# A change to a kernel

A Trainium2 kernel in Tile for eight cores. Each change is traced through the code before it is run; then its result is given, and at the end why.

## The inputs

From the reference program:

~~~python
kernel_name = 'mk_prb_d1_jaxref_r8_f93990'
~~~

The reference program's inputs, by name, type and shape, before any split over the cores:

~~~text
L0_attn_x: bfloat16 [4, 512, 128]
L0_attn_wq_lin: bfloat16 [128, 128]
L0_attn_bq_lin: bfloat16 [128]
L0_attn_wk_lin: bfloat16 [128, 128]
L0_attn_bk_lin: bfloat16 [128]
L0_attn_wv_lin: bfloat16 [128, 128]
L0_attn_bv_lin: bfloat16 [128]
L0_attn_wq_loc: bfloat16 [128, 128]
L0_attn_bq_loc: bfloat16 [128]
L0_attn_wk_loc: bfloat16 [128, 128]
L0_attn_bk_loc: bfloat16 [128]
L0_attn_wv_loc: bfloat16 [128, 128]
L0_attn_bv_loc: bfloat16 [128]
L0_attn_wo: bfloat16 [128, 128]
L0_attn_bo: bfloat16 [128]
L0_attn_wg1: bfloat16 [384, 128]
L0_attn_bg1: bfloat16 [128]
L0_attn_wg2: bfloat16 [128, 128]
L0_attn_bg2: bfloat16 [128]
L0_attn_rel_bias: bfloat16 [129, 16]
L0_attn_ln_g: bfloat16 [128]
L0_attn_ln_b: bfloat16 [128]
L0_ffn_ln_g: bfloat16 [128]
L0_ffn_ln_b: bfloat16 [128]
L0_ffn_abel_w: bfloat16 [128, 128]
L0_ffn_abel_b: bfloat16 [128]
L0_ffn_gate_w_moe: bfloat16 [128, 8]
L0_ffn_gate_b_moe: bfloat16 [8]
L0_ffn_w1: bfloat16 [8, 128, 512]
L0_ffn_b1: bfloat16 [8, 512]
L0_ffn_w2: bfloat16 [8, 512, 128]
L0_ffn_b2: bfloat16 [8, 128]
L0_ffn_gens: bfloat16 [3, 128, 128]
L0_ffn_mix_w: bfloat16 [256, 1]
L0_ffn_mix_b: bfloat16 [1]
~~~

## The kernel

This version passes the check below.

~~~python
import numpy as np
import ml_dtypes
import concourse.bass as bass
from concourse import mybir
from concourse.replica_groups import PhysicalAddress, get_dma_mask_from_physical, logical_to_physical_core_id
BF = mybir.dt.bfloat16
F32 = mybir.dt.float32
AF = mybir.ActivationFunctionType
OP = mybir.AluOpType
EPS = 1e-5
NEG = -1.0e30
NSQ = 4
DEN_LO, DEN_HI = 1e-25, 1e30
R8 = [list(range(8))]
def input_shard_spec():
    return {"L0_attn_x": (("core_a", "core_b"), None, None)}
def _consts():
    c = np.zeros((128, 256), np.float32)
    c[:, 0:128] = np.eye(128)
    c[:, 128:256] = np.eye(128)[::-1]
    d = np.zeros((128, 264), np.float32)
    d[:, 0:128] = 2.0 * np.eye(128)
    d[:, 128:256] = 0.5 * np.eye(128)
    d[:, 256:264] = 1.0
    d[0:32, 256] = 0.0
    d[96:128, 263] = 0.0
    return c.astype(ml_dtypes.bfloat16), d.astype(ml_dtypes.bfloat16)
def _consts32():
    c = np.zeros((128, 164), np.float32)
    c[:, 0:128] = np.eye(128)
    c[:, 128:144] = np.tile(np.arange(8), 2)[None, :]
    for i in range(4):
        c[:, 144 + i] = ((np.arange(128) // 8) % 4 == i) * 8.0 ** -0.5
    for i in range(16):
        c[8 * i:8 * i + 8, 148 + i] = 8.0 ** -0.5
    return c
def kernel(tc, ins, outs):
    nc = tc.nc
    A = {k[len("L0_attn_"):]: v for k, v in ins.items() if k.startswith("L0_attn_")}
    F = {k[len("L0_ffn_"):]: v for k, v in ins.items() if k.startswith("L0_ffn_")}
    out = outs[0]
    c_a, c_b = _consts()
    cba_d = nc.inline_tensor(c_a, "cba")
    cbb_d = nc.inline_tensor(c_b, "cbb")
    c32_d = nc.inline_tensor(_consts32(), "c32")
    neg_d = nc.inline_tensor(np.full((16, 126), NEG, np.float32).astype(ml_dtypes.bfloat16), "negs")
    V, S, G, PE = nc.vector, nc.scalar, nc.gpsimd, nc.tensor
    mm = PE.matmul
    pid_v = V.partition_id()
    own_v = pid_v % 2
    with (
        tc.sbuf_pool(name="sb", bufs=1) as sb,
        tc.tile_pool(name="dr", bufs=1, space=bass.MemoryType.DRAM) as dr,
        tc.psum_pool(name="pb", bufs=2) as pb,
        tc.psum_pool(name="pa", bufs=2) as pa,
        tc.psum_pool(name="pf", bufs=1) as pf,
        tc.psum_pool(name="px", bufs=1) as px,
    ):
        T = lambda shape, dt, name: sb.tile(shape, dt, name=name)
        big = lambda: pb.tile([128, 1024], F32, name="big")
        sml = lambda: pa.tile([128, 512], F32, name="sml")
        smlb = lambda: pa.tile([128, 512], BF, name="sml")
        ffb = lambda: pf.tile([128, 512], F32, name="ffb")
        ffbb = lambda: pf.tile([128, 512], BF, name="ffb")
        xpb = lambda: px.tile([128, 512], F32, name="xpb")
        xpbb = lambda: px.tile([128, 512], BF, name="xpb")
        S.preload_act_table_set("natural_log_exp_and_others")
        x_sb = T([128, 4, 128], BF, "x_sb")
        xr = A["x"][0].rearrange("(a p t) d -> p a t d", a=2, t=2)
        nc.sync.dma_start(out=x_sb[:, 0:2], in_=xr[:, 0])
        nc.scalar.dma_start(out=x_sb[:, 2:4], in_=xr[:, 1])
        tzd = dr.tile([16, 192], BF, name="tzd")
        rb = A["rel_bias"][:, :]
        nc.scalar.dma_start(out=tzd[:, 63:128], in_=bass.AP(rb.tensor, rb.offset + 96 * 16, [[1, 16], [-16, 65]]))
        tz_ap = tzd[:]
        nc.gpsimd.dma_start(out=bass.AP(tz_ap.tensor, tz_ap.offset, [[192, 16], [128, 2], [1, 63]]),
                            in_=neg_d[:, :].rearrange("h (a b) -> h a b", a=2))
        b1z = T([128, 128], BF, "b1z")
        V.memset(b1z[64:128, :], 0.0)
        wz = T([128, 512], BF, "wz")
        V.memset(wz[:], 0.0)
        hT = T([128, 576], BF, "hT")
        V.memset(hT[:, 0:32], 0.0)
        V.memset(hT[:, 544:576], 0.0)
        early = T([128, 2], BF, "early")
        V.memset(early[:, bass.ds(own_v, 1)], 0.0)
        brow = T([128, 4, 128], BF, "brow")
        one1 = T([128, 1], BF, "one1")
        onesf = T([128, 1], F32, "onesf")
        V.memset(onesf[:], 1.0)
        negone = T([128, 1], F32, "negone")
        V.memset(negone[:], -1.0)
        V.memset(one1[:], 1.0)
        V.memset(brow[:], 0.0)
        vcb = T([128, 12], BF, "vcb")
        vc = T([128, 12], F32, "vc")
        col = lambda i: vc[:, i:i + 1]
        bcol = lambda i: vcb[:, i:i + 1]
        LNG, LNB, BQL, BKL, FG, FB, BVL, BG1, BG2 = range(9)
        def vcol(i, v, eng):
            eng.dma_start(out=vcb[:, i:i + 1], in_=v[:].unsqueeze(1))
        def load(ap, shape, name, eng=nc.sync):
            t = T(shape, BF, name)
            eng.dma_start(out=t[:], in_=ap)
            return t
        ci = T([128, 256], BF, "ci")
        nc.sync.dma_start(out=ci[:], in_=cba_d[:, 0:256])
        ident, flip = ci[:, 0:128], ci[:, 128:256]
        vcol(LNG, A["ln_g"], nc.sync)
        vcol(LNB, A["ln_b"], nc.sync)
        wq_l = load(A["wq_loc"][:, :], [128, 128], "wq_l")
        wk_l = load(A["wk_loc"][:, :], [128, 128], "wk_l")
        c32 = T([128, 164], F32, "c32")
        nc.sync.dma_start(out=c32[:], in_=c32_d[:, :])
        ident32 = c32[:, 0:128]
        iota16 = c32[:, 128:144].rearrange("p (t e) -> p t e", t=2)
        vcol(BQL, A["bq_loc"], nc.gpsimd)
        vcol(BKL, A["bk_loc"], nc.gpsimd)
        vcol(FG, F["ln_g"], nc.gpsimd)
        vcol(FB, F["ln_b"], nc.gpsimd)
        nc.gpsimd.dma_start(out=b1z[0:32, :], in_=F["b1"].rearrange("e (c f) -> (e c) f", f=128))
        nc.gpsimd.dma_start(out=b1z[32:64, :], in_=F["b1"].rearrange("e (c f) -> (e c) f", f=128))
        gbb = load(F["gate_b_moe"][:].unsqueeze(0).to_broadcast([128, 8]), [128, 8], "gbb", nc.gpsimd)
        nc.gpsimd.dma_start(out=brow[0:1, 0, :], in_=A["bk_lin"][:].unsqueeze(0))
        nc.gpsimd.dma_start(out=brow[0:1, 2, :], in_=A["bq_lin"][:].unsqueeze(0))
        wv_l = load(A["wv_loc"][:, :], [128, 128], "wv_l")
        wkv = T([128, 256], BF, "wkv")
        nc.sync.dma_start(out=wkv[:, 0:128], in_=A["wk_lin"][:, :])
        gens = T([128, 3, 128], BF, "gens")
        nc.sync.dma_start(out=gens[:], in_=F["gens"].rearrange("g p d -> p g d"))
        cb2 = T([128, 264], BF, "cb2")
        nc.sync.dma_start(out=cb2[:], in_=cbb_d[:, :])
        ident2, identh = cb2[:, 0:128], cb2[:, 128:256]
        nc.sync.dma_start(out=wkv[:, 128:256], in_=A["wv_lin"][:, :])
        bvb = load(A["bv_lin"][:].unsqueeze(0).to_broadcast([128, 128]), [128, 128], "bvb")
        gw = load(F["gate_w_moe"][:, :], [128, 8], "gw")
        wq = load(A["wq_lin"][:, :], [128, 128], "wq")
        w1 = T([128, 8, 512], BF, "w1")
        for e in range(0, 8, 2):
            nc.sync.dma_start(out=w1[:, e:e + 2, :], in_=F["w1"][e:e + 2].rearrange("e p f -> p e f"))
        vcol(BVL, A["bv_loc"], nc.sync)
        vcol(BG1, A["bg1"], nc.sync)
        vcol(BG2, A["bg2"], nc.sync)
        wg1 = T([128, 3, 128], BF, "wg1")
        nc.sync.dma_start(out=wg1[:], in_=A["wg1"].rearrange("(c p) d -> p c d", p=128))
        b2 = load(F["b2"][:, :], [8, 128], "b2")
        bob = load(A["bo"][:].unsqueeze(0).to_broadcast([128, 128]), [128, 128], "bob")
        w2 = T([128, 8, 4, 128], BF, "w2")
        for e in range(0, 8, 2):
            nc.sync.dma_start(out=w2[:, e:e + 2, :, :], in_=F["w2"][e:e + 2].rearrange("e (c p) d -> p e c d", p=128))
            if e == 0:
                wg2 = load(A["wg2"][:, :], [128, 128], "wg2")
                wo = load(A["wo"][:, :], [128, 128], "wo")
                aw = load(F["abel_w"][:, :], [128, 128], "aw")
                nc.sync.dma_start(out=brow[0:1, 3, :], in_=F["abel_b"][:].unsqueeze(0))
                mwa = load(F["mix_w"][0:128, :].rearrange("a c -> c a").to_broadcast([128, 128]), [128, 128], "mwa")
                mwc = load(F["mix_w"][128:256, :], [128, 1], "mwc")
                mbb = load(F["mix_b"][:].unsqueeze(0).to_broadcast([128, 1]), [128, 1], "mbb")
        BT = T([128, 16, 64], BF, "BT")
        base_ap = tzd[:]
        nc.scalar.dma_start(out=BT[:], in_=bass.AP(base_ap.tensor, base_ap.offset, [[1, 128], [192, 16], [1, 64]]))
        E_ = mybir.EngineType
        with tc.manual_schedule(engines={E_.PE, E_.DVE, E_.Activation, E_.Pool}):
            def warm(n, N=512):
                for _ in range(n):
                    mm(pwarm[:, 0:N], lhsT=wz[:, 0:128], rhs=wz[:, 0:N], start=True, stop=True)
            pwarm = ffb()
            st = T([128, 4, 6], F32, "st")
            mv = T([128, 4, 4], F32, "mv")
            vv = T([128, 4, 2], F32, "vv")
            xh = T([128, 4, 128], BF, "xh")
            psT = smlb()
            warm(9)
            for u in range(2):
                sl = slice(2 * u, 2 * u + 2)
                for t in (2 * u, 2 * u + 1):
                    V.bn_stats(st[:, t, :], x_sb[:, t, :])
                for t in (2 * u, 2 * u + 1):
                    V.bn_aggr(mv[:, t, 0:2], st[:, t, :])
                V.tensor_scalar(vv[:, sl, 0], mv[:, sl, 1], 1.0 + EPS, EPS * EPS, OP.mult, OP.add)
                V.tensor_scalar(vv[:, sl, 1], mv[:, sl, 1], EPS, None, OP.add)
                S.activation(vv[:, sl, :], vv[:, sl, :], AF.Ln)
                S.activation(mv[:, sl, 2:4], vv[:, sl, :], AF.Exp, scale=-0.5)
            S.copy(vc[:, 0:2], vcb[:, 0:2])
            for u in range(2):
                for t in (2 * u, 2 * u + 1):
                    V.tensor_scalar(xh[:, t, :], x_sb[:, t, :], mv[:, t, 0:1], mv[:, t, 2:3], OP.subtract, OP.mult)
                    PE.transpose(psT[:, t * 128:(t + 1) * 128], xh[:, t, :], ident)
                S.activation(hT[:, 32 + 256 * u:288 + 256 * u].rearrange("d (p t) -> d t p", t=2),
                             psT[:, 256 * u:256 * u + 256].rearrange("d (t p) -> d t p", t=2),
                             AF.Identity, bias=col(LNB), scale=col(LNG))
            mvo = T([128, 2, 4], F32, "mvo")
            V.tensor_copy(mvo[:], mv[:, bass.ds(own_v * 2, 2), :])
            xo = T([128, 2, 128], BF, "xo")
            V.tensor_copy(xo[:], x_sb[:, bass.ds(own_v * 2, 2), :])
            xho = T([128, 2, 128], F32, "xho")
            pso = xpb()
            for t in range(2):
                V.tensor_scalar(xho[:, t, :], xo[:, t, :], mvo[:, t, 0:1], mvo[:, t, 2:3], OP.subtract, OP.mult)
                PE.transpose(pso[:, t * 128:(t + 1) * 128], xho[:, t, :], ident32)
            V.tensor_copy(vc[:, 2:6], vcb[:, 2:6])
            hw = T([128, 320], BF, "hw")
            V.tensor_copy(hw[:], hT[:, bass.ds(own_v * 256, 320)])
            hown = hw[:, 32:288]
            pqq = sml()
            mm(pqq[:, 0:256], lhsT=wq_l[:, :], rhs=hown, start=True, stop=True)
            pk = sml()
            mm(pk[:, 0:320], lhsT=wk_l[:, :], rhs=hw[:, :], start=True, stop=True)
            warm(2)
            qT = T([128, 256], BF, "qT")
            S.activation(qT[:], pqq[:, 0:256], AF.Identity, bias=bcol(BQL))
            xnT32 = T([128, 256], F32, "xnT32")
            V.tensor_scalar(xnT32[:], pso[:, 0:256], col(FG), col(FB), OP.mult, OP.add)
            kT = T([128, 320], BF, "kT")
            V.tensor_scalar(kT[:], pk[:, 0:320], col(BKL), None, OP.add)
            qp = T([128, 4, 256], BF, "qp")
            for i in range(4):
                V.tensor_scalar(qp[:, i, :], qT[:], c32[:, 144 + i:145 + i], None, OP.mult)
            xnT = T([128, 256], BF, "xnT")
            V.tensor_copy(xnT[:], xnT32[:])
            P = T([128, 2, 2, 2, 2, 4, 64], BF, "P")
            scs = {}
            def score_bias(r, jp, first=True):
                if first:
                    scs[r, jp] = big()
                sc = scs[r, jp]
                for jj in range(2):
                    h0 = 4 * (2 * jp + jj) + 2 * r
                    rhs = BT[:, h0:h0 + 2, :].unsqueeze(2).to_broadcast([128, 2, 4, 64])
                    mm(sc[:, jj * 512:(jj + 1) * 512].rearrange("p (a b q) -> p a b q", a=2, b=4), lhsT=flip, rhs=rhs,
                       start=first, stop=True, skip_group_check=True)
            def scores(r, late=False):
                for ii in range(2):
                    for b in range(4):
                        for j in range(4):
                            i = 2 * r + ii
                            c0 = (j % 2) * 512 + ii * 256 + b * 64
                            mm(scs[r, j // 2][:, c0:c0 + 64], lhsT=kT[32 * j:32 * j + 32, 64 * b:64 * b + 128],
                               rhs=qp[32 * j:32 * j + 32, i, 64 * b:64 * b + 64], start=late and j >= 2 and ii == 0 and b == 0, stop=True,
                               skip_group_check=True)
            def exps(r, jp):
                S.activation(P[:, r, jp].rearrange("p j i b q -> p (j i b q)"), scs[r, jp][:], AF.Exp)
            xps = {}
            def xmm(s, XB):
                pp = sml()
                xps[s] = pp
                a, b = pp[:, 0:128], pp[:, 128:256]
                last = s == NSQ
                mm(a, lhsT=B2T[:] if s == 0 else XB[:, 1, :], rhs=U[:] if s == 0 else XB[:, 0, :], start=True, stop=not last)
                if last:
                    mm(a, lhsT=ident, rhs=ident, start=False, stop=True)
                mm(b, lhsT=U[:] if s == 0 else XB[:, 0, :], rhs=B2T[:] if s == 0 else XB[:, 1, :], start=True, stop=not last)
                if last:
                    mm(b, lhsT=ident, rhs=ident, start=False, stop=True)
            def xev(s, XB):
                XN = T([128, 2, 128], BF, f"XB{s + 1}")
                f = lambda t: t[:].rearrange("p a d -> p (a d)")
                V.scalar_tensor_tensor(f(XN), f(XB), 2.0 if s else 1.0, xps[s][:, 0:256], OP.mult, OP.add)
                return XN
            G.memset(brow[32:33, 0:4:2, :], 1.0)
            va = T([128, 4, 129], BF, "va")
            G.memset(va[:, :, 128:129], 1.0)
            sc2 = T([128, 2, 2], F32, "sc2")
            G.tensor_scalar(sc2[:, 0, :], mvo[:, :, 3], 2.0, 1.0, OP.mult, OP.add)
            G.tensor_tensor(sc2[:, 1, :], mvo[:, :, 3], mvo[:, :, 0], OP.mult)
            G.tensor_scalar(sc2[:, 1, :], sc2[:, 1, :], -2.0, None, OP.mult)
            base = T([128, 2, 128], F32, "base")
            for t in range(2):
                G.tensor_scalar(base[:, t, :], xo[:, t, :], sc2[:, 0, t:t + 1], sc2[:, 1, t:t + 1], OP.mult, OP.add)
            mask4 = T([128, 4], BF, "mask4")
            V.tensor_copy(mask4[:], cb2[:, bass.ds(own_v * 4 + 256, 4)])
            gw32 = T([128, 8], F32, "gw32")
            V.tensor_copy(gw32[:], gw[:])
            vl = T([128, 4, 16, 9], BF, "vl")
            V.tensor_copy(vl[:, :, :, 8], mask4[:].unsqueeze(2).to_broadcast([128, 4, 16]))
            G.tensor_copy(vc[:, 6:9], vcb[:, 6:9])
            bg2h = T([128, 1], F32, "bg2h")
            G.tensor_scalar(bg2h[:], col(BG2), 0.5, None, OP.mult)
            woh = T([128, 128], BF, "woh")
            G.tensor_scalar(woh[:], wo[:], 0.5, None, OP.mult)
            mbh = T([128, 1], F32, "mbh")
            G.tensor_scalar(mbh[:], mbb[:], 0.5, None, OP.mult)
            G.tensor_tensor(base[:], base[:], bob[:].unsqueeze(1).to_broadcast([128, 2, 128]), OP.add)
            score_bias(0, 0)
            scs[0, 1] = big()
            scores(0, late=True)
            score_bias(0, 1, first=False)
            exps(0, 0)
            exps(0, 1)
            psv2 = xpb()
            for b in range(4):
                mm(psv2[:, b * 128:(b + 1) * 128], lhsT=hw[:, 64 * b:64 * b + 128], rhs=wv_l[:, :], start=True, stop=True)
            V.tensor_copy(vl[:, :, :, 0:8], psv2[:].rearrange("p (b h d) -> p b h d", b=4, d=8))
            pkk = sml()
            mm(pkk[:].rearrange("p (t a) -> p t a", t=4), lhsT=one1[:, 0:1].to_broadcast([128, 128]), rhs=brow[:, 0:1, :].to_broadcast([128, 4, 128]),
               start=True, stop=True)
            for t in range(4):
                mm(pkk[:, t * 128:(t + 1) * 128], lhsT=hT[:, 32 + t * 128:160 + t * 128], rhs=wkv[:, 0:128], start=False, stop=True,
                   skip_group_check=True)
            pkk4 = pkk[:].rearrange("p (t a) -> p t a", t=4)
            ek = T([128, 4, 128], BF, "ek")
            S.activation(ek[:], pkk4, AF.Exp, bias=negone[:, 0:1])
            pl = ffb()
            for t in range(2):
                mm(pl[:, t * 8:t * 8 + 8], lhsT=xnT32[:, t * 128:(t + 1) * 128], rhs=gw32[:, :], start=True, stop=True)
            lg = T([128, 2, 8], F32, "lg")
            V.tensor_tensor(lg[:], pl[:, 0:16].rearrange("p (t e) -> p t e", t=2), gbb[:].unsqueeze(1).to_broadcast([128, 2, 8]), OP.add)
            mx8 = T([128, 2, 8], F32, "mx8")
            ix8 = T([128, 2, 8], mybir.dt.uint32, "ix8")
            for t in range(2):
                V.max(mx8[:, t, :], lg[:, t, :])
            pp_ = T([128, 2, 2], F32, "pp_")
            V.tensor_tensor(pp_[:, :, 0], mx8[:, :, 0], mx8[:, :, 1], OP.subtract)
            score_bias(1, 0)
            psq = ffb()
            mm(psq[:, 0:256], lhsT=brow[:, 2, :], rhs=one1[:, 0:1].to_broadcast([128, 256]), start=True, stop=False)
            mm(psq[:, 0:256], lhsT=wq[:, :], rhs=hown, start=False, stop=True)
            eq = T([128, 256], BF, "eq")
            S.activation(eq[:], psq[:, 0:256], AF.Exp, bias=negone[:, 0:1])
            pt = T([128, 2], F32, "pt")
            S.activation(pt[:], pp_[:, :, 0], AF.Exp, scale=-1.0)
            score_bias(1, 1)
            scores(1)
            exps(1, 0)
            exps(1, 1)
            pvv = sml()
            for t in range(4):
                mm(pvv[:, t * 128:(t + 1) * 128], lhsT=hT[:, 32 + t * 128:160 + t * 128], rhs=wkv[:, 128:256], start=True, stop=True)
            phk = T([128, 4, 128], BF, "phk")
            V.scalar_tensor_tensor(phk[:], ek[:], 1.0, pkk4, OP.min, OP.max)
            phq = T([128, 256], BF, "phq")
            V.scalar_tensor_tensor(phq[:], eq[:], 1.0, psq[:, 0:256], OP.min, OP.max)
            V.tensor_tensor(va[:, :, 0:128], pvv[:].rearrange("p (t a) -> p t a", t=4), bvb[:].unsqueeze(1).to_broadcast([128, 4, 128]),
                            OP.add)
            moe = T([128, 2, 128], F32, "moe")
            moeb = T([128, 2, 128], BF, "moeb")
            abel = T([128, 2, 128], F32, "abel")
            lab = T([128, 2, 2], F32, "lab")
            jun2 = T([128, 128], F32, "jun2")
            junk = T([128, 1, 2, 128], F32, "junk")
            hid = [T([128, 4, 256], BF, f"hid{e}") for e in range(8)]
            p1s = {}
            pes = {}
            def ffn1(e):
                p1_ = big()
                p1s[e] = p1_
                r0 = 4 * e
                for g in range(2):
                    rows, k = slice(32 * g, 32 * g + 32), r0 + 32 * g + 2 * g
                    mm(p1_[:, 512 * g:512 * g + 256], lhsT=b1z[rows, :], rhs=ident[rows, k:k + 1].to_broadcast([32, 256]),
                       start=True, stop=True)
                for c in range(4):
                    mm(p1_[:, c * 256:(c + 1) * 256], lhsT=w1[:, e, c * 128:(c + 1) * 128], rhs=xnT[:, :], start=(c % 2 == 1),
                       stop=True, skip_group_check=True)
            def gelu(e):
                p4 = p1s[e][:].rearrange("p (a b t) -> p a b t", a=2, b=2)
                S.activation(hid[e][:].rearrange("p (a b) t -> p a b t", b=2)[:, :, 0], p4[:, :, 0], AF.Gelu)
                for c in (1, 3):
                    S.activation(hid[e][:, c], p1s[e][:, c * 256:(c + 1) * 256], AF.Gelu, bias=b1c[:, 4 * e + c:4 * e + c + 1])
            def ffn2(e):
                pe = big() if e == 6 else ffb() if e in (1, 3, 5) else xpb()
                pes[e] = pe
                for t in range(2):
                    for c in range(4):
                        mm(pe[:, t * 128:(t + 1) * 128], lhsT=hid[e][:, c, t * 128:(t + 1) * 128], rhs=w2[:, e, c, :],
                           start=(c == 0), stop=(c == 3))
            def acc(e, ts=(0, 1)):
                for t in ts:
                    V.scalar_tensor_tensor((moeb if e == 5 else moe)[:, t, :], pes[e][:, t * 128:(t + 1) * 128], wd[:, t, e:e + 1], moe[:, t, :],
                                           OP.mult, OP.add)
            pv = xpb()
            pv4 = pv[:, 0:288].rearrange("p (t h e) -> p t h e", t=2, e=9)
            def values(r, jp):
                for j in (2 * jp, 2 * jp + 1):
                    for ii in range(2):
                        h = 4 * j + 2 * r + ii
                        for b in range(4):
                            p0 = 64 * (b % 2)
                            mm(pv4[p0:p0 + 64, b // 2, h, :], lhsT=P[:, r, j // 2, j % 2, ii, b, :], rhs=vl[:, b, h, :],
                               start=True, stop=True)
            psk = sml()
            def lin_kv():
                for t in range(4):
                    mm(psk[:, 0:129], lhsT=phk[:, t, :], rhs=va[:, t, :], start=(t == 0), stop=(t == 3))
            values(0, 0)
            values(0, 1)
            pbc = ffbb()
            PE.transpose(pbc[:, 0:128], b1z[:, :], ident)
            lin_kv()
            b1c = T([128, 32], F32, "b1c")
            V.tensor_copy(b1c[:], pbc[:, 0:32])
            kv = T([128, 129], BF, "kv")
            V.tensor_copy(kv[:], psk[:, 0:129])
            ffn1(0)
            gelu(0)
            XB = T([128, 2, 128], BF, "XB0")
            V.tensor_scalar(XB[:, 0], gens[:, bass.ds(pid_v % 3, 1), :].rearrange("p a d -> p (a d)"), 2.0 ** -NSQ, None, OP.mult)
            for t in range(2):
                V.max_index(ix8[:, t, :], mx8[:, t, :], lg[:, t, :])
            ixf = T([128, 2, 2], F32, "ixf")
            V.tensor_copy(ixf[:], ix8[:, :, 0:2])
            psn = sml()
            psn2 = psn[:, 0:258].rearrange("p (t e) -> p t e", t=2)
            for t in range(2):
                mm(psn2[:, t, :], lhsT=phq[:, t * 128:(t + 1) * 128], rhs=kv[:, :], start=True, stop=True)
            pgt = ffbb()
            PE.transpose(pgt[:, 0:128], XB[:, 0, :], ident)
            rd = T([128, 2], F32, "rd")
            V.tensor_scalar(rd[:], psn2[:, :, 128], 1e-6, None, OP.add)
            V.tensor_copy(XB[:, 1], pgt[:, 0:128])
            V.reciprocal(rd[:], rd[:])
            wd = T([128, 2, 8], F32, "wd")
            wa = T([128, 2, 8], F32, "wa")
            V.tensor_scalar(pp_[:, :, 0], pt[:], 1.0, None, OP.add)
            lin = T([128, 2, 128], BF, "lin")
            V.tensor_tensor(lin[:], psn2[:, :, 0:128], rd[:].unsqueeze(2).to_broadcast([128, 2, 128]), OP.mult)
            V.reciprocal(pp_[:, :, 0], pp_[:, :, 0])
            for k, w_ in ((0, wa), (1, wd)):
                V.tensor_tensor(w_[:], iota16, ixf[:, :, k:k + 1].to_broadcast([128, 2, 8]), OP.is_equal)
            V.tensor_tensor(pp_[:, :, 1], pp_[:, :, 0], pt[:], OP.mult)
            ffn1(1)
            gelu(1)
            values(1, 0)
            values(1, 1)
            pp = ffb()
            mm(pp[:, 0:128], lhsT=XB[:, 1, :], rhs=XB[:, 0, :], start=True, stop=True)
            mm(pp[:, 128:256], lhsT=XB[:, 0, :], rhs=XB[:, 1, :], start=True, stop=True)
            plt = smlb()
            for t in range(2):
                PE.transpose(plt[:, t * 128:(t + 1) * 128], lin[:, t, :], ident)
            for k, w_ in ((0, wa), (1, wd)):
                V.tensor_tensor(w_[:], w_[:], pp_[:, :, k:k + 1].to_broadcast([128, 2, 8]), OP.mult)
            rw = T([128, 2, 16], F32, "rw")
            V.reciprocal(rw[:], pv4[:, :, :, 8])
            V.tensor_tensor(wd[:], wd[:], wa[:], OP.add)
            win = T([128, 2, 16, 8], BF, "win")
            V.tensor_tensor(win[:], pv4[:, :, :, 0:8], rw[:].unsqueeze(3).to_broadcast([128, 2, 16, 8]), OP.mult)
            ffn1(2)
            gelu(2)
            okf = T([128, 2, 16], F32, "okf")
            cnt = T([128, 1], F32, "cnt")
            V.tensor_scalar(okf[:], pv4[:, :, :, 8], DEN_LO, None, OP.is_ge)
            V.scalar_tensor_tensor(okf[:], pv4[:, :, :, 8], DEN_HI, okf[:], OP.is_le, OP.mult, accum_out=cnt[:, 0:1])
            linT = T([128, 256], BF, "linT")
            V.tensor_copy(linT[:], plt[:, 0:256])
            pwt = sml()
            for t in range(2):
                PE.transpose(pwt[0:8, t * 128:(t + 1) * 128], wd[:, t, :], ident32)
            plw = smlb()
            for t in range(2):
                PE.transpose(plw[:, t * 128:(t + 1) * 128], win[:, t].rearrange("p h d -> p (h d)"), ident)
            wdT = T([8, 256], BF, "wdT")
            V.tensor_copy(wdT[:], pwt[0:8, 0:256])
            winT = T([128, 256], BF, "winT")
            V.tensor_scalar(winT[:], plw[:, 0:256], col(BVL), None, OP.add)
            ffn2(0)
            B2T = T([128, 128], BF, "B2T")
            V.tensor_copy(B2T[:], pp[:, 128:256])
            U = T([128, 128], BF, "U")
            u0 = T([128, 128], F32, "u0")
            V.scalar_tensor_tensor(u0[:], pp[:, 0:128], 0.25, XB[:, 0], OP.mult, OP.add)
            ffn1(3)
            gelu(3)
            pb2 = sml()
            for t in range(2):
                mm(pb2[:, t * 128:(t + 1) * 128], lhsT=wdT[:, t * 128:(t + 1) * 128], rhs=b2[:, :], start=True, stop=True)
            mm(pb2[0:1, 256:257], lhsT=cnt[:, 0:1], rhs=onesf[:, 0:1], start=True, stop=True)
            V.scalar_tensor_tensor(U[:], u0[:], 1.0 / 6.0, identh, OP.mult, OP.add)
            V.tensor_copy(moe[:].rearrange("p t d -> p (t d)"), pb2[:, 0:256])
            pg = sml()
            mm(pg[:, 0:256], lhsT=wg1[:, 2, :], rhs=hown, start=True, stop=False)
            mm(pg[:, 0:256], lhsT=wg1[:, 1, :], rhs=winT[:, :], start=False, stop=False)
            mm(pg[:, 0:256], lhsT=wg1[:, 0, :], rhs=linT[:, :], start=False, stop=True)
            badi = T([1, 1], mybir.dt.int32, "badi")
            V.tensor_scalar(badi[:], pb2[0:1, 256:257], 4095.5, None, OP.is_lt)
            g1 = T([128, 256], BF, "g1")
            V.tensor_scalar(g1[:], pg[:, 0:256], col(BG1), 0.0, OP.add, OP.max)
            xmm(0, XB)
            XB = xev(0, XB)
            acc(0)
            ffn1(4)
            gelu(4)
            ffn2(1)
            xmm(1, XB)
            XB = xev(1, XB)
            acc(1)
            dlt = T([128, 256], BF, "dlt")
            V.tensor_tensor(dlt[:], linT[:], winT[:], OP.subtract)
            sm_ = T([128, 256], BF, "sm_")
            V.tensor_tensor(sm_[:], linT[:], winT[:], OP.add)
            pg2 = sml()
            mm(pg2[:, 0:256], lhsT=wg2[:, :], rhs=g1[:, :], start=True, stop=True)
            th = T([128, 256], BF, "th")
            S.activation(th[:], pg2[:, 0:256], AF.Tanh, bias=bg2h[:, 0:1], scale=0.5)
            ffn1(5)
            gelu(5)
            xmm(2, XB)
            XB = xev(2, XB)
            ffn2(2)
            acc(2)
            xmm(3, XB)
            XB = xev(3, XB)
            ffn1(6)
            gelu(6)
            xmm(4, XB)
            XB = xev(4, XB)
            allx = T([128, 8, 256], BF, "allx")
            with tc.collective(replica_groups=R8, shared_outs=[allx[:]], sems=1, stream="rot") as cc:
                (rc0,) = cc.sems
                cc.remote_dma_broadcast_einops(allx[:], XB[:].rearrange("p a d -> p (a d)"), remote_sem=rc0,
                                               repeat="R p f -> S p R f")
                cc.wait_inc(rc0, 16, acquire=[allx[:]])
            V.tensor_tensor(dlt[:], dlt[:], th[:], OP.mult)
            mx = T([128, 256], BF, "mx")
            V.tensor_tensor(mx[:], sm_[:], dlt[:], OP.add)
            ffn2(3)
            acc(3)
            pab = sml()
            mm(pab[:, 0:256].rearrange("p (t d) -> p t d", t=2), lhsT=one1[:, 0:1].to_broadcast([128, 128]), rhs=brow[:, 3:4, :].to_broadcast([128, 2, 128]),
               start=True, stop=True)
            for t in range(2):
                mm(pab[:, t * 128:(t + 1) * 128], lhsT=xnT[:, t * 128:(t + 1) * 128], rhs=aw[:, :], start=False, stop=True,
                   skip_group_check=True)
            ffn1(7)
            S.activation(abel[:].rearrange("p t d -> p (t d)"), pab[:, 0:256], AF.Gelu)
            gelu(7)
            pao = sml()
            for t in range(2):
                mm(pao[:, t * 128:(t + 1) * 128], lhsT=mx[:, t:256:2], rhs=woh[:, :], start=True, stop=True)
            ba = T([128, 2, 128], F32, "ba")
            G.tensor_tensor(ba[:], base[:], abel[:], OP.add)
            ffn2(4)
            base2 = T([128, 2, 128], F32, "base2")
            V.tensor_tensor(base2[:], pao[:, 0:256].rearrange("p (t d) -> p t d", t=2), ba[:], OP.add)
            bad_r = nc.values_load(badi[0:1, 0:1], engines=[E_.PE, E_.DVE, E_.Activation, E_.Pool, E_.SP], min_val=0, max_val=1)
            with tc.If(bad_r > 0):
                fz = T([128, 4], BF, "fz")
                V.tensor_scalar(fz[:], mask4[:], -1.0, -NEG, OP.add, OP.mult)
                qh = T([128, 256], BF, "qh")
                smx, sdn = T([128, 2], F32, "smx"), T([128, 2], F32, "sdn")
                sx, sy, sp = T([128, 2, 128], F32, "sx"), T([128, 2, 128], F32, "sy"), T([128, 2, 128], BF, "sp")
                spT = T([128, 2, 128], BF, "spT")
                bc = lambda t: t[:].unsqueeze(2).to_broadcast([128, 2, 128])
                bth, vlh = T([128, 64], BF, "bth"), T([128, 4, 8], BF, "vlh")
                with tc.For_i(0, 16) as h:
                    V.tensor_scalar(qh[:], qT[:], c32[:, bass.ds(148 + h, 1)], None, OP.mult)
                    V.tensor_copy(bth[:], BT[:, bass.ds(h, 1), :].rearrange("p a q -> p (a q)"))
                    V.tensor_copy(vlh[:], vl[:, :, bass.ds(h, 1), 0:8].rearrange("p b a d -> p b (a d)"))
                    ps_ = sml()
                    for b in range(4):
                        o_ = ps_[64 * (b % 2):64 * (b % 2) + 64, 128 * (b // 2):128 * (b // 2) + 128]
                        mm(o_, lhsT=qh[:, 64 * b:64 * b + 64], rhs=kT[:, 64 * b:64 * b + 128], start=True, stop=False)
                        mm(o_, lhsT=bth[:, :], rhs=flip, start=False, stop=False)
                        mm(o_, lhsT=fz[:, b:b + 1].to_broadcast([128, 64]), rhs=ident, start=False, stop=True)
                    p3 = ps_[:, 0:256].rearrange("p (b k) -> p b k", b=2)
                    V.tensor_reduce(smx[:], p3, axis=mybir.AxisListType.X, op=OP.max)
                    V.tensor_tensor(sx[:], p3, bc(smx), OP.subtract)
                    S.activation(sx[:], sx[:], AF.Tanh, scale=0.5)
                    V.tensor_scalar(sy[:], sx[:], -1.0, 1.0, OP.mult, OP.add)
                    V.reciprocal(sy[:], sy[:])
                    V.scalar_tensor_tensor(sy[:], sx[:], 1.0, sy[:], OP.add, OP.mult)
                    V.tensor_reduce(sdn[:], sy[:], axis=mybir.AxisListType.X, op=OP.add)
                    V.reciprocal(sdn[:], sdn[:])
                    V.tensor_tensor(sp[:], sy[:], bc(sdn), OP.mult)
                    pT_ = smlb()
                    for u in range(2):
                        PE.transpose(pT_[:, 128 * u:128 * u + 128], sp[:, u, :], ident)
                    V.tensor_copy(spT[:].rearrange("p a q -> p (a q)"), pT_[:, 0:256])
                    po_ = sml()
                    for b in range(4):
                        mm(po_[64 * (b % 2):64 * (b % 2) + 64, 8 * (b // 2):8 * (b // 2) + 8], lhsT=spT[:, b // 2, 64 * (b % 2):64 * (b % 2) + 64],
                           rhs=vlh[:, b, :], start=True, stop=True)
                    V.tensor_copy(win[:, :, bass.ds(h, 1), :].rearrange("p t a d -> p t (a d)"), po_[:, 0:16].rearrange("p (t d) -> p t d", t=2))
                pw_ = smlb()
                for t in range(2):
                    PE.transpose(pw_[:, t * 128:(t + 1) * 128], win[:, t].rearrange("p h d -> p (h d)"), ident)
                V.tensor_scalar(winT[:], pw_[:, 0:256], col(BVL), None, OP.add)
                ph_ = sml()
                mm(ph_[:, 0:256], lhsT=wg1[:, 2, :], rhs=hown, start=True, stop=False)
                mm(ph_[:, 0:256], lhsT=wg1[:, 1, :], rhs=winT[:, :], start=False, stop=False)
                mm(ph_[:, 0:256], lhsT=wg1[:, 0, :], rhs=linT[:, :], start=False, stop=True)
                V.tensor_scalar(g1[:], ph_[:, 0:256], col(BG1), 0.0, OP.add, OP.max)
                pi_ = sml()
                mm(pi_[:, 0:256], lhsT=wg2[:, :], rhs=g1[:, :], start=True, stop=True)
                S.activation(th[:], pi_[:, 0:256], AF.Tanh, bias=bg2h[:, 0:1], scale=0.5)
                V.tensor_tensor(dlt[:], linT[:], winT[:], OP.subtract)
                V.tensor_tensor(sm_[:], linT[:], winT[:], OP.add)
                V.tensor_tensor(dlt[:], dlt[:], th[:], OP.mult)
                V.tensor_tensor(mx[:], sm_[:], dlt[:], OP.add)
                pj_ = sml()
                for t in range(2):
                    mm(pj_[:, t * 128:(t + 1) * 128], lhsT=mx[:, t:256:2], rhs=woh[:, :], start=True, stop=True)
                V.tensor_tensor(base2[:], pj_[:, 0:256].rearrange("p (t d) -> p t d", t=2), ba[:], OP.add)
            acc(4)
            G.tensor_tensor(junk[:, 0], abel[:], mwa[:].unsqueeze(1).to_broadcast([128, 2, 128]), OP.mult)
            ffn2(5)
            acc(5)
            pr = big()
            mm(pr[:, 0:128], lhsT=allx[:, 1, 0:128], rhs=allx[:, 0, 128:256], start=True, stop=True)
            mm(pr[:, 128:129], lhsT=allx[:, 2, 128:256], rhs=mwc[:, :], start=True, stop=True)
            e2u = T([128, 129], BF, "e2u")
            G.tensor_copy(e2u[:, 0:128], allx[:, 2, 0:128])
            e01T = T([128, 128], BF, "e01T")
            S.copy(e01T[:], pr[:, 0:128])
            S.copy(e2u[:, 128:129], pr[:, 128:129])
            for t in range(2):
                S.activation(jun2[:], junk[:, 0, t, :], AF.Copy, accum_out=lab[:, 0, t:t + 1])
            G.tensor_scalar(lab[:, 1, :], lab[:, 0, :], 0.5, mbh[:, 0:1], OP.mult, OP.add)
            ffn2(6)
            ys = T([128, 2, 2, 128], BF, "ys")
            for t in range(2):
                S.activation(ys[:, 0, t, :], pes[6][:, t * 128:(t + 1) * 128], AF.Copy, scale=wd[:, t, 6:7])
            ffn2(7)
            pz = sml()
            mm(pz[:, 0:129], lhsT=e01T[:, :], rhs=e2u[:, :], start=True, stop=True)
            rot = T([128, 129], BF, "rot")
            S.copy(rot[:], pz[:, 0:129])
            moeT = T([128, 256], BF, "moeT")
            d_ = T([128, 2, 128], F32, "d_")
            res = T([128, 2, 128], BF, "res")
            gt = T([128, 2], F32, "gt")
            pmts = [ffb(), sml()]
            for t in range(2):
                V.tensor_scalar(ys[:, 1, t, :], pes[7][:, t * 128:(t + 1) * 128], wd[:, t, 7:8], None, OP.mult)
            for t in range(2):
                mm(pmts[t][:, 0:128], lhsT=moeb[:, t, :], rhs=ident, start=True, stop=False)
            for k in range(2):
                for t in range(2):
                    mm(pmts[t][:, 0:128], lhsT=ys[:, k, t, :], rhs=ident, start=False, stop=k == 1)
            S.copy(moeT[:, 0:128], pmts[0][:, 0:128])
            V.tensor_copy(moeT[:, 128:256], pmts[1][:, 0:128])
            pns, pzs = [big(), big()], [pz, xpb()]
            for t in range(2):
                mm(pzs[t][:, 256:257], lhsT=moeT[:, t * 128:(t + 1) * 128], rhs=rot[:, 128:129], start=True, stop=True)
                mm(pns[t][:, 0:128], lhsT=moeT[:, t * 128:(t + 1) * 128], rhs=rot[:, 0:128], start=True, stop=True)
                S.activation(gt[:, t:t + 1], pzs[t][:, 256:257], AF.Tanh, bias=lab[:, 1, t:t + 1], scale=0.5)
                S.activation(gt[:, t:t + 1], gt[:, t:t + 1], AF.Copy, bias=0.5, scale=0.5)
                V.tensor_tensor(d_[:, t, :], pns[t][:, 0:128], abel[:, t, :], OP.subtract)
            for t in range(2):
                V.scalar_tensor_tensor(res[:, t, :], d_[:, t, :], gt[:, t:t + 1], base2[:, t, :], OP.mult, OP.add)
        every = T([128, 8, 256], BF, "every")
        G.memset(every[:], 0.0)
        with tc.collective(replica_groups=R8, shared_outs=[every[:]], sems=1, stream="out") as cc:
            (recv,) = cc.sems
            for arm in tc.SwitchCoreId([mybir.EngineType.Pool], n=128):
                rank = arm.logical % 8
                base_l = arm.logical - rank
                phys = [logical_to_physical_core_id(base_l + r, arm.node_id_4) for r in range(8)]
                masks = [get_dma_mask_from_physical(p, phys[0]) for p in phys]
                dst = PhysicalAddress.from_phys(phys[0], node_id=arm.node_id_4)
                cc.remote_dma(every[:, rank, :], res[:].rearrange("p t d -> p (t d)"), remote_sem=recv, pid=dst.pnc,
                              routing_id=dst.rid, dma_engine_mask=masks[rank])
                if rank == 0:
                    cc.wait_inc(recv, sum(bin(m).count("1") for m in masks), acquire=[every[:]])
        nc.sync.dma_start(out=out.rearrange("b (u p t) d -> p (b u) (t d)", p=128, t=2), in_=every[:])
~~~

## The check

Each version is built for the chip and then run in the instruction-level simulator with its race detector on. The run must end, and the outputs must be finite and agree with the reference within bounds. A version can fail by a data race, a semaphore race, a deadlock, NaN or inf, wrong values, a read of memory that it has not written, or a refusal by the build. The simulator fills memory that was never written with NaN and refuses most reads of bytes that still belong to an earlier tile. Tile gives a tile its slot at its first write; tiles of one tag take their slots in the order in which the code first writes them, while other ready work may be reordered; a deadlock over slots is found when the kernel is built. The race detector takes semaphore waits and drains, with what follows from them, as order. Queue order serves between TensorE's matmuls and transposes, except in the row-tile case below; on another engine it does not order a compute instruction's write after an earlier compute instruction's read, whatever the distance. It also counts as data races, when nothing orders them, two engines on one PSUM bank and 32-partition quadrant, reads included; two matmuls from different row tiles of one tiling mode into one bank and quadrant; and two Pool instructions in which different Q7 cores both read or both write the same 16 partitions, the cores being counted from each operand's start partition. A wait on an engine's compute instruction covers its earlier compute instructions. Most reads of SBUF or PSUM bytes last written under another tensor's name are refused, padding included.

## Change 1, to the kernel above

~~~diff
--- before.py
+++ after.py
@@ -76,7 +76,7 @@
         nc.gpsimd.dma_start(out=bass.AP(tz_ap.tensor, tz_ap.offset, [[192, 16], [128, 2], [1, 63]]),
                             in_=neg_d[:, :].rearrange("h (a b) -> h a b", a=2))
         b1z = T([128, 128], BF, "b1z")
-        V.memset(b1z[64:128, :], 0.0)
+        V.memset(b1z[:], 0.0)
         wz = T([128, 512], BF, "wz")
         V.memset(wz[:], 0.0)
         hT = T([128, 576], BF, "hT")
@@ -119,7 +119,6 @@
         vcol(FG, F["ln_g"], nc.gpsimd)
         vcol(FB, F["ln_b"], nc.gpsimd)
         nc.gpsimd.dma_start(out=b1z[0:32, :], in_=F["b1"].rearrange("e (c f) -> (e c) f", f=128))
-        nc.gpsimd.dma_start(out=b1z[32:64, :], in_=F["b1"].rearrange("e (c f) -> (e c) f", f=128))
         gbb = load(F["gate_b_moe"][:].unsqueeze(0).to_broadcast([128, 8]), [128, 8], "gbb", nc.gpsimd)
         nc.gpsimd.dma_start(out=brow[0:1, 0, :], in_=A["bk_lin"][:].unsqueeze(0))
         nc.gpsimd.dma_start(out=brow[0:1, 2, :], in_=A["bq_lin"][:].unsqueeze(0))
@@ -300,29 +299,19 @@
             pkk4 = pkk[:].rearrange("p (t a) -> p t a", t=4)
             ek = T([128, 4, 128], BF, "ek")
             S.activation(ek[:], pkk4, AF.Exp, bias=negone[:, 0:1])
-            pl = ffb()
-            for t in range(2):
-                mm(pl[:, t * 8:t * 8 + 8], lhsT=xnT32[:, t * 128:(t + 1) * 128], rhs=gw32[:, :], start=True, stop=True)
-            lg = T([128, 2, 8], F32, "lg")
-            V.tensor_tensor(lg[:], pl[:, 0:16].rearrange("p (t e) -> p t e", t=2), gbb[:].unsqueeze(1).to_broadcast([128, 2, 8]), OP.add)
-            mx8 = T([128, 2, 8], F32, "mx8")
-            ix8 = T([128, 2, 8], mybir.dt.uint32, "ix8")
-            for t in range(2):
-                V.max(mx8[:, t, :], lg[:, t, :])
-            pp_ = T([128, 2, 2], F32, "pp_")
-            V.tensor_tensor(pp_[:, :, 0], mx8[:, :, 0], mx8[:, :, 1], OP.subtract)
-            score_bias(1, 0)
-            psq = ffb()
+            psq = sml()
             mm(psq[:, 0:256], lhsT=brow[:, 2, :], rhs=one1[:, 0:1].to_broadcast([128, 256]), start=True, stop=False)
             mm(psq[:, 0:256], lhsT=wq[:, :], rhs=hown, start=False, stop=True)
             eq = T([128, 256], BF, "eq")
             S.activation(eq[:], psq[:, 0:256], AF.Exp, bias=negone[:, 0:1])
-            pt = T([128, 2], F32, "pt")
-            S.activation(pt[:], pp_[:, :, 0], AF.Exp, scale=-1.0)
+            score_bias(1, 0)
             score_bias(1, 1)
             scores(1)
             exps(1, 0)
             exps(1, 1)
+            pl = ffb()
+            for t in range(2):
+                mm(pl[:, t * 8:t * 8 + 8], lhsT=xnT32[:, t * 128:(t + 1) * 128], rhs=gw32[:, :], start=True, stop=True)
             pvv = sml()
             for t in range(4):
                 mm(pvv[:, t * 128:(t + 1) * 128], lhsT=hT[:, 32 + t * 128:160 + t * 128], rhs=wkv[:, 128:256], start=True, stop=True)
@@ -330,6 +319,16 @@
             V.scalar_tensor_tensor(phk[:], ek[:], 1.0, pkk4, OP.min, OP.max)
             phq = T([128, 256], BF, "phq")
             V.scalar_tensor_tensor(phq[:], eq[:], 1.0, psq[:, 0:256], OP.min, OP.max)
+            lg = T([128, 2, 8], F32, "lg")
+            V.tensor_tensor(lg[:], pl[:, 0:16].rearrange("p (t e) -> p t e", t=2), gbb[:].unsqueeze(1).to_broadcast([128, 2, 8]), OP.add)
+            mx8 = T([128, 2, 8], F32, "mx8")
+            ix8 = T([128, 2, 8], mybir.dt.uint32, "ix8")
+            for t in range(2):
+                V.max(mx8[:, t, :], lg[:, t, :])
+            pp_ = T([128, 2, 2], F32, "pp_")
+            V.tensor_tensor(pp_[:, :, 0], mx8[:, :, 0], mx8[:, :, 1], OP.subtract)
+            pt = T([128, 2], F32, "pt")
+            S.activation(pt[:], pp_[:, :, 0], AF.Exp, scale=-1.0)
             V.tensor_tensor(va[:, :, 0:128], pvv[:].rearrange("p (t a) -> p t a", t=4), bvb[:].unsqueeze(1).to_broadcast([128, 4, 128]),
                             OP.add)
             moe = T([128, 2, 128], F32, "moe")
@@ -341,21 +340,23 @@
             hid = [T([128, 4, 256], BF, f"hid{e}") for e in range(8)]
             p1s = {}
             pes = {}
+            PE_BIAS = (0, 1)
             def ffn1(e):
                 p1_ = big()
                 p1s[e] = p1_
                 r0 = 4 * e
-                for g in range(2):
-                    rows, k = slice(32 * g, 32 * g + 32), r0 + 32 * g + 2 * g
-                    mm(p1_[:, 512 * g:512 * g + 256], lhsT=b1z[rows, :], rhs=ident[rows, k:k + 1].to_broadcast([32, 256]),
+                pe_bias = e in PE_BIAS
+                if pe_bias:
+                    mm(p1_[:, 0:512], lhsT=b1z[:, :], rhs=ident[:, r0:r0 + 2].unsqueeze(2).to_broadcast([128, 2, 256]),
                        start=True, stop=True)
                 for c in range(4):
-                    mm(p1_[:, c * 256:(c + 1) * 256], lhsT=w1[:, e, c * 128:(c + 1) * 128], rhs=xnT[:, :], start=(c % 2 == 1),
+                    mm(p1_[:, c * 256:(c + 1) * 256], lhsT=w1[:, e, c * 128:(c + 1) * 128], rhs=xnT[:, :], start=(c >= 2 or not pe_bias),
                        stop=True, skip_group_check=True)
             def gelu(e):
-                p4 = p1s[e][:].rearrange("p (a b t) -> p a b t", a=2, b=2)
-                S.activation(hid[e][:].rearrange("p (a b) t -> p a b t", b=2)[:, :, 0], p4[:, :, 0], AF.Gelu)
-                for c in (1, 3):
+                pe_bias = e in PE_BIAS
+                if pe_bias:
+                    S.activation(hid[e][:, 0:2].rearrange("p c t -> p (c t)"), p1s[e][:, 0:512], AF.Gelu)
+                for c in range(2 if pe_bias else 0, 4):
                     S.activation(hid[e][:, c], p1s[e][:, c * 256:(c + 1) * 256], AF.Gelu, bias=b1c[:, 4 * e + c:4 * e + c + 1])
             def ffn2(e):
                 pe = big() if e == 6 else ffb() if e in (1, 3, 5) else xpb()
@@ -384,6 +385,7 @@
                     mm(psk[:, 0:129], lhsT=phk[:, t, :], rhs=va[:, t, :], start=(t == 0), stop=(t == 3))
             values(0, 0)
             values(0, 1)
+            ffn1(0)
             pbc = ffbb()
             PE.transpose(pbc[:, 0:128], b1z[:, :], ident)
             lin_kv()
@@ -391,7 +393,6 @@
             V.tensor_copy(b1c[:], pbc[:, 0:32])
             kv = T([128, 129], BF, "kv")
             V.tensor_copy(kv[:], psk[:, 0:129])
-            ffn1(0)
             gelu(0)
             XB = T([128, 2, 128], BF, "XB0")
             V.tensor_scalar(XB[:, 0], gens[:, bass.ds(pid_v % 3, 1), :].rearrange("p a d -> p (a d)"), 2.0 ** -NSQ, None, OP.mult)
@@ -399,6 +400,8 @@
                 V.max_index(ix8[:, t, :], mx8[:, t, :], lg[:, t, :])
             ixf = T([128, 2, 2], F32, "ixf")
             V.tensor_copy(ixf[:], ix8[:, :, 0:2])
+            values(1, 0)
+            values(1, 1)
             psn = sml()
             psn2 = psn[:, 0:258].rearrange("p (t e) -> p t e", t=2)
             for t in range(2):
@@ -420,8 +423,6 @@
             V.tensor_tensor(pp_[:, :, 1], pp_[:, :, 0], pt[:], OP.mult)
             ffn1(1)
             gelu(1)
-            values(1, 0)
-            values(1, 1)
             pp = ffb()
             mm(pp[:, 0:128], lhsT=XB[:, 1, :], rhs=XB[:, 0, :], start=True, stop=True)
             mm(pp[:, 128:256], lhsT=XB[:, 0, :], rhs=XB[:, 1, :], start=True, stop=True)
@@ -437,6 +438,12 @@
             V.tensor_tensor(win[:], pv4[:, :, :, 0:8], rw[:].unsqueeze(3).to_broadcast([128, 2, 16, 8]), OP.mult)
             ffn1(2)
             gelu(2)
+            B2T = T([128, 128], BF, "B2T")
+            V.tensor_copy(B2T[:], pp[:, 128:256])
+            U = T([128, 128], BF, "U")
+            u0 = T([128, 128], F32, "u0")
+            V.scalar_tensor_tensor(u0[:], pp[:, 0:128], 0.25, XB[:, 0], OP.mult, OP.add)
+            V.scalar_tensor_tensor(U[:], u0[:], 1.0 / 6.0, identh, OP.mult, OP.add)
             okf = T([128, 2, 16], F32, "okf")
             cnt = T([128, 1], F32, "cnt")
             V.tensor_scalar(okf[:], pv4[:, :, :, 8], DEN_LO, None, OP.is_ge)
@@ -449,24 +456,23 @@
             plw = smlb()
             for t in range(2):
                 PE.transpose(plw[:, t * 128:(t + 1) * 128], win[:, t].rearrange("p h d -> p (h d)"), ident)
+            ffn1(3)
+            xmm(0, XB)
+            XB = xev(0, XB)
             wdT = T([8, 256], BF, "wdT")
             V.tensor_copy(wdT[:], pwt[0:8, 0:256])
             winT = T([128, 256], BF, "winT")
             V.tensor_scalar(winT[:], plw[:, 0:256], col(BVL), None, OP.add)
             ffn2(0)
-            B2T = T([128, 128], BF, "B2T")
-            V.tensor_copy(B2T[:], pp[:, 128:256])
-            U = T([128, 128], BF, "U")
-            u0 = T([128, 128], F32, "u0")
-            V.scalar_tensor_tensor(u0[:], pp[:, 0:128], 0.25, XB[:, 0], OP.mult, OP.add)
-            ffn1(3)
+            xmm(1, XB)
+            XB = xev(1, XB)
             gelu(3)
             pb2 = sml()
             for t in range(2):
                 mm(pb2[:, t * 128:(t + 1) * 128], lhsT=wdT[:, t * 128:(t + 1) * 128], rhs=b2[:, :], start=True, stop=True)
             mm(pb2[0:1, 256:257], lhsT=cnt[:, 0:1], rhs=onesf[:, 0:1], start=True, stop=True)
-            V.scalar_tensor_tensor(U[:], u0[:], 1.0 / 6.0, identh, OP.mult, OP.add)
             V.tensor_copy(moe[:].rearrange("p t d -> p (t d)"), pb2[:, 0:256])
+            ffn1(4)
             pg = sml()
             mm(pg[:, 0:256], lhsT=wg1[:, 2, :], rhs=hown, start=True, stop=False)
             mm(pg[:, 0:256], lhsT=wg1[:, 1, :], rhs=winT[:, :], start=False, stop=False)
@@ -475,14 +481,12 @@
             V.tensor_scalar(badi[:], pb2[0:1, 256:257], 4095.5, None, OP.is_lt)
             g1 = T([128, 256], BF, "g1")
             V.tensor_scalar(g1[:], pg[:, 0:256], col(BG1), 0.0, OP.add, OP.max)
-            xmm(0, XB)
-            XB = xev(0, XB)
             acc(0)
-            ffn1(4)
             gelu(4)
+            xmm(2, XB)
+            XB = xev(2, XB)
             ffn2(1)
-            xmm(1, XB)
-            XB = xev(1, XB)
+            ffn1(5)
             acc(1)
             dlt = T([128, 256], BF, "dlt")
             V.tensor_tensor(dlt[:], linT[:], winT[:], OP.subtract)
@@ -490,20 +494,17 @@
             V.tensor_tensor(sm_[:], linT[:], winT[:], OP.add)
             pg2 = sml()
             mm(pg2[:, 0:256], lhsT=wg2[:, :], rhs=g1[:, :], start=True, stop=True)
-            th = T([128, 256], BF, "th")
-            S.activation(th[:], pg2[:, 0:256], AF.Tanh, bias=bg2h[:, 0:1], scale=0.5)
-            ffn1(5)
-            gelu(5)
-            xmm(2, XB)
-            XB = xev(2, XB)
-            ffn2(2)
-            acc(2)
             xmm(3, XB)
             XB = xev(3, XB)
             ffn1(6)
-            gelu(6)
+            gelu(5)
+            th = T([128, 256], BF, "th")
+            S.activation(th[:], pg2[:, 0:256], AF.Tanh, bias=bg2h[:, 0:1], scale=0.5)
+            ffn2(2)
+            acc(2)
             xmm(4, XB)
             XB = xev(4, XB)
+            gelu(6)
             allx = T([128, 8, 256], BF, "allx")
             with tc.collective(replica_groups=R8, shared_outs=[allx[:]], sems=1, stream="rot") as cc:
                 (rc0,) = cc.sems
~~~

### Trace

1. Hunks in diff order:
   - `b1z`: `V.memset(b1z[:], 0.0)` now covers all 128 partitions, and the DMA into `b1z[32:64, :]` is gone.
   - Gate block: `pl`, `lg`, `mx8`, `pp_` and `pt` move below `exps(1, 1)`. `psq` goes from tag `ffb` to tag `sml`.
   - `ffn1`/`gelu`: for e in (0, 1), one K=128 bias matmul over columns 0:512. For all other e and chunks the bias comes from `b1c` through ScalarE.
   - `ffn1(0)` moves above `pbc`; `values(1, *)` moves above `psn`.
   - `B2T`, `u0` and `U` move up after `gelu(2)`.
   - `ffn1(3)`, `xmm(0)` and `xev(0)` move between the `plw` transposes and the `wdT` copy. `xmm(1)`/`xev(1)` follow `ffn2(0)`.
   - `ffn1(4)`, `xmm(2)`, `ffn1(5)`, `xmm(3)`, `ffn1(6)`, `th`, `xmm(4)` and `gelu(6)` are re-placed, up to the collective.

2. `b1z`: is every row written before its reads? VectorE zeroes 0:128, then the remaining DMA fills 0:32, a tracked write after write. `b1c` copies `pbc[:, 0:32]`, the transposes of rows 0..31, so column 4e+c is b1 of expert e, chunk c. Rows 32..127 are finite zeros, so the K=128 contraction picks up nothing else.

3. Bias matmul for e=0: `ident[:, 0:2]` broadcast to [128, 2, 256] gives 512 columns, exactly one 2 KiB bank. Columns 0:256 receive b1 row 0 and columns 256:512 row 1. For e=1, r0=4 selects rows 4 and 5. The output is written `p1_[:, 0:512]`, two-dimensional against a three-dimensional rhs. The element counts agree (512 = 2·256), but the printed lines do not show whether the builder also compares ranks.

4. Accumulation flags in `ffn1`. With `pe_bias`, c=0 and 1 use start=False and add onto the bias. Chunks c=2 and 3 use start=True in the second bank. The c=3 start clears that bank's written bits, but chunk 2 is already complete and, as the Trainium skill's PSUM page says, such a start clears bits and not data. Without `pe_bias`, all four are single complete matmuls, two per bank. `gelu` then adds `b1c` column 4e+c for c from 2 or from 0, so no bias is doubled or lost.

5. Tag `big` has two slots. `ffn1(0)` needs `exps(1, 0)`, `ffn1(1)` needs `exps(1, 1)`, and `ffn1(2)` needs `gelu(0)`. `ffn1(3)` needs `gelu(1)`, `ffn1(4)` needs `gelu(2)`, `ffn1(5)` needs `gelu(3)`, and `ffn1(6)` needs `gelu(4)`. Every one of these readers stands earlier in the text than the writer, so no cycle is made through `big`.

6. Tag `ffb` has one slot, taken by `pwarm`, `pl`, `pbc`, `pgt`, `pp`, `pes[1]` and later tiles. `pbc` waits for the `lg` add, which follows `phk` and `phq` on VectorE. Those need `ek`, `eq`, `pkk` and `psq`, all produced on PE before `pbc`. `pp` waits for the `XB[:, 1]` copy, which is earlier. `pes[1]` waits for `B2T` and `u0`, also earlier. Tag `xpb`: `ffn2(0)` waits for the reads of `pv` by `win`, `rw`, `okf` and `cnt`, all before it.

7. Tag `sml` comes from `pa`, with `bufs=2`, one bank each. By first write the order is `psT`, `pqq`, `pk`, `pkk`, `psq`, `pvv`, `psk`, `psn`, `plt`, `pwt`, `plw`, then the tiles of `xmm(0)` and `xmm(1)`, then `pb2`. Does the new `psq` hurt? `pvv` takes the slot freed by `phk` or `phq`, which need only matmuls issued before `pvv`. `psk` takes the other slot after that. `psn` takes the slot of `pvv` after the `va` add, and `plt` takes that of `psk` after the `kv` copy. No wait here closes a cycle.

8. Next trips: call the slots 0 and 1, with `psn` in 0 and `plt` in 1. `pwt` takes slot 0 once `rd` and `lin` have read `psn`; both stand earlier. `plw` takes slot 1 once `V.tensor_copy(linT[:], plt[:, 0:256])` is done; it stands before `pwt`. After the `plw` transposes both slots are live, `pwt` in 0 and `plw` in 1.

9. Who releases those two? `pwt` is read only by `V.tensor_copy(wdT[:], pwt[0:8, 0:256])`. `plw` is read only by `V.tensor_scalar(winT[:], plw[:, 0:256], col(BVL), None, OP.add)`. In the new text the lines before them are `ffn1(3)`, `xmm(0, XB)` and `XB = xev(0, XB)`.

10. `xmm(0)` runs `pp = sml()` and then writes `pp[:, 0:128]`, so it needs a third `sml` slot. That matmul must wait for the `wdT` copy or the `winT` op. Both are VectorE instructions placed after `xev(0)`. `xev(0)` is `V.scalar_tensor_tensor(f(XN), f(XB), 1.0, xps[0][:, 0:256], ...)`, which needs both groups of `xmm(0)`.

11. Could VectorE run `wdT` ahead of `xev(0)`? The region is `tc.manual_schedule(engines={E_.PE, E_.DVE, E_.Activation, E_.Pool})`, which names DVE and PE, so their streams keep the order of the text. The Trainium skill's PSUM page describes the VectorE queue as strict FIFO, so the hardware does not pass `xev(0)` either. The builder's handling of `manual_schedule` is not printed; its name and the care with which the lines are placed indicate text order.

12. So the cycle is: `xmm(0)` on PE waits for slot 0 or 1, a slot waits for `wdT` or `winT` on VectorE, those wait behind `xev(0)`, and `xev(0)` waits for `xmm(0)`. No other engine reads `pwt` or `plw`. In the earlier text `xmm(0)` came after `pb2` and `pg`. There the `moe` copy and the `badi` compare, which read `pb2`, preceded `xev(0)` on VectorE, so a slot came free.

13. Remaining places, briefly. `xmm(1)` would find a slot once `xev(0)` has read the tile of `xmm(0)`, and `xev(0)` precedes `xev(1)`. `xmm(2)` would take the slot of `pb2` after `badi`. `pg2` follows `g1`. `xmm(4)` needs `th`, which follows `gelu(5)` on ScalarE, whose `ffn1(5)` is earlier on PE. `U` and `B2T` are written before `xmm(0)` reads them. None of these adds a second cycle.

14. Weighing: the slot cycle at `xmm(0)` holds for any timing as long as VectorE and PE keep text order. It would be met when the kernel is built, before any numbers exist. The rank of the `ffn1` output is an open point of less weight. The forecast is a deadlock over the two `sml` slots; only a scheduler free to lift `wdT` or `winT` above `xev(0)` would avoid it.

Verdict before the run: it deadlocks (chance of passing: 9 in 100).

### Result

The version deadlocked.

~~~text
concourse.bass_interp.DeadlockException: Deadlock detected!
Tile sml_607 (needed by I-608, InstMatmult from kernel.py::248) is waiting for a slot of tag 'sml' (without tag= or offset=, a tile's tag is its name) of pool 'pa' (bufs=2); all of that tag's slots are held by sml_596, sml_599.
If the tiles on a line above must be live at the same time, raise bufs= for their tag or give some of them another tag.
Core 0, ins I-609, InstMatmult from kernel.py::251 deadlocked waiting for instruction I-608, InstMatmult from kernel.py::248 to start in instruction I-609
Core 0, ins I-611, InstTensorScalarPtr from kernel.py::257 deadlocked waiting for instruction I-609, InstMatmult from kernel.py::251 to complete in instruction I-611
Core 0, ins I-611, InstTensorScalarPtr from kernel.py::257 deadlocked waiting for instruction I-608, InstMatmult from kernel.py::248 to complete in instruction I-611
Core 0, ins I-613, InstTensorCopy from kernel.py::463 deadlocked waiting for instruction I-611, InstTensorScalarPtr from kernel.py::257 to start in instruction I-613
Core 0, ins I-615, InstTensorScalarPtr from kernel.py::465 deadlocked waiting for instruction I-613, InstTensorCopy from kernel.py::463 to start in instruction I-615
Core 0, ins I-617, InstMatmult from kernel.py::366 deadlocked waiting for instruction I-609, InstMatmult from kernel.py::251 to start in instruction I-617
Core 0, ins I-618, InstMatmult from kernel.py::366 deadlocked waiting for instruction I-617, InstMatmult from kernel.py::366 to start in instruction I-618
Core 0, ins I-619, InstMatmult from kernel.py::366 deadlocked waiting for instruction I-618, InstMatmult from kernel.py::366 to start in instruction I-619
Core 0, ins I-621, InstMatmult from kernel.py::366 deadlocked waiting for instruction I-620, InstMatmult from /
~~~

## Trying a fix

Step 12 found it: `sml_607` and I-608 are `xmm(0)`, likely `sml_596` and `sml_599` are `pwt` and `plw`, I-611 is `xev(0)`, and I-613 and I-615 are the `wdT` and `winT` reads behind it. Both reads must precede the pair; `ffn1(3)` can stay.

~~~diff
--- before.py
+++ after.py
@@ -458,10 +458,10 @@
                 PE.transpose(plw[:, t * 128:(t + 1) * 128], win[:, t].rearrange("p h d -> p (h d)"), ident)
             ffn1(3)
-            xmm(0, XB)
-            XB = xev(0, XB)
             wdT = T([8, 256], BF, "wdT")
             V.tensor_copy(wdT[:], pwt[0:8, 0:256])
             winT = T([128, 256], BF, "winT")
             V.tensor_scalar(winT[:], plw[:, 0:256], col(BVL), None, OP.add)
+            xmm(0, XB)
+            XB = xev(0, XB)
             ffn2(0)
             xmm(1, XB)
~~~

Both reads now wait only for earlier transposes, so `xmm(0)` and `xmm(1)` get the two slots; `pb2` and `pg` follow `xev(0)` and `xev(1)`, and `xmm(2)` follows `badi`. No tile or byte is added. A hidden fault could still lie in the new `ffn1` bias or the later order, but the flags add up, the later slot waits point backward, and the rank question did not stop construction, so a pass is likely. Chance of passing: 88 in 100.

The patched version passed the check.

The run confirms that the slot ring is gone and that no other fault stops the check; the patched version was not run on a chip. The patch cures the fault. "Both reads must precede the pair" is false: the `wdT` copy alone frees the slot `xmm(0)` needs. The `winT` move gives up `xev(0)` ahead of `winT`. "wait only for earlier transposes" is false too: `winT` also needs `col(BVL)`, copied by Pool.

## Why change 1 failed

The stated slot rule decides it: a tile's first write waits until a slot of its tag is free, and `sml` has two. VectorE keeps text order here, as the first run shows, and both held tiles are read on VectorE alone, so one of those reads has to stand ahead of any VectorE instruction that needs the new tile. Before the change, `wdT`, `winT`, the `moe` copy and `badi` all stood ahead of `xev(0)`.

On a chip. The build stops while the instructions are being ordered, so no program exists and nothing reaches a chip.

The trace in hindsight. The forecast was right, by the true cause. Steps 8 to 12 decided it, and they hold. Steps 6 and 13 have false words. Step 6 says "Those need `ek`, `eq`, `pkk` and `psq`, all produced on PE"; `ek` and `eq` are `S.activation` results, on ScalarE. Nothing followed from it, as both stand before `pbc`. Step 13 says "`xmm(4)` needs `th`"; `xev(3)`, whose result `xmm(4)` reads anyway, frees the slot of `xmm(3)`, so no wait for `th` is needed. Nothing followed from that either. Step 11 inferred that VectorE keeps text order; the message of the first run confirms it. The rank question of step 3 is settled for the checker by the patched version, which keeps that `ffn1` and passed.

To carry over. When a matmul that opens a new PSUM tile is moved up in a manually ordered region, list the live tiles of its tag against `bufs`, and check that a reader freeing one stands ahead of the first instruction on that reader's engine that needs the new matmul.
